# Reordering of the per-sequence step on GpSimd, ScalarE and VectorE: row routing, and the high/low split of expert weights

A Trainium2 kernel in raw Bass, reviewed for correctness before it was run.

## The reference

~~~python
import numpy as np
import jax
import jax.numpy as jnp
def _softmax(x, axis=-1):
    return jax.nn.softmax(x, axis=axis)
def _gelu(x):
    return jax.nn.gelu(x, approximate=True)
def _silu(x):
    return jax.nn.silu(x)
def _sigmoid(x):
    return jax.nn.sigmoid(x)
def _layernorm(x, axis=-1, eps=1e-05):
    m = jnp.mean(x, axis=axis, keepdims=True)
    v = jnp.var(x, axis=axis, keepdims=True)
    return (x - m) / jnp.sqrt(v + eps)
def _scatter_add(tgt, idx, src, axis=0):
    return tgt.at[idx].add(src)
def _segment_sum(src, seg, n):
    return jax.ops.segment_sum(src, seg, n)
kernel_name = 'mk_seq_postln_d1_jaxref_r8_65a276'
def setup_inputs(seed: int=0):
    np.random.seed(seed)
    _w = jnp.asarray
    def _L0_attn_setup():
        import jax, jax.numpy as jnp
        import numpy as np
        B_SZ, SEQ, D_MODEL = (2, 64, 128)
        EXPAND, HEAD_DIM = (2, 64)
        D_INNER = EXPAND * D_MODEL
        N_HEADS = D_INNER // HEAD_DIM
        D_STATE = 64
        EPS = 1e-06
        PROJ_DIM = 2 * D_INNER + 2 * N_HEADS * D_STATE + N_HEADS
        def _rope(x, theta):
            x0, x1 = (x[..., 0::2], x[..., 1::2])
            c, s = (jnp.cos(theta), jnp.sin(theta))
            y = jnp.stack([x0 * c - x1 * s, x0 * s + x1 * c], axis=-1)
            return y.reshape(x.shape)
        key = jax.random.key(seed)
        k = jax.random.split(key, 5)
        return {'hidden': jax.random.normal(k[0], (B_SZ, SEQ, D_MODEL), jnp.float32), 'W_in': 0.02 * jax.random.normal(k[1], (D_MODEL, PROJ_DIM), jnp.float32), 'dt_bias': 0.5 * jax.random.normal(k[2], (N_HEADS,), jnp.float32), 'A_log': 0.5 * jax.random.normal(k[3], (N_HEADS,), jnp.float32), 'norm_weight': jnp.ones((D_INNER,), jnp.float32), 'W_out': 0.02 * jax.random.normal(k[4], (D_INNER, D_MODEL), jnp.float32)}
    _L0_attn_in = _L0_attn_setup()
    def _L0_ffn_setup():
        import jax, jax.numpy as jnp
        import numpy as np
        D_MODEL = 128
        D_FF = 512
        N_EXP = 8
        TOP_K = 2
        def _gelu(x):
            return jax.nn.gelu(x, approximate=False)
        key = jax.random.key(seed)
        ks = jax.random.split(key, 12)
        s = 0.02
        return {'x': jax.random.normal(ks[0], (4, 256, D_MODEL), dtype=jnp.float32), 'shared_w1': jax.random.normal(ks[1], (D_MODEL, D_FF), dtype=jnp.float32) * s, 'shared_b1': jnp.zeros((D_FF,), jnp.float32), 'shared_w2': jax.random.normal(ks[2], (D_FF, D_MODEL), dtype=jnp.float32) * s, 'shared_b2': jnp.zeros((D_MODEL,), jnp.float32), 'router_w': jax.random.normal(ks[3], (D_MODEL, N_EXP), dtype=jnp.float32) * s, 'router_b': jnp.zeros((N_EXP,), jnp.float32), 'exp_w1': jax.random.normal(ks[4], (N_EXP, D_MODEL, D_FF), dtype=jnp.float32) * s, 'exp_b1': jnp.zeros((N_EXP, D_FF), jnp.float32), 'exp_w2': jax.random.normal(ks[5], (N_EXP, D_FF, D_MODEL), dtype=jnp.float32) * s, 'exp_b2': jnp.zeros((N_EXP, D_MODEL), jnp.float32)}
    _L0_ffn_in = _L0_ffn_setup()
    _d = {'L0_attn_hidden': _L0_attn_in['hidden'], 'L0_attn_W_in': _L0_attn_in['W_in'], 'L0_attn_dt_bias': _L0_attn_in['dt_bias'], 'L0_attn_A_log': _L0_attn_in['A_log'], 'L0_attn_norm_weight': _L0_attn_in['norm_weight'], 'L0_attn_W_out': _L0_attn_in['W_out'], 'L0_ffn_shared_w1': _L0_ffn_in['shared_w1'], 'L0_ffn_shared_b1': _L0_ffn_in['shared_b1'], 'L0_ffn_shared_w2': _L0_ffn_in['shared_w2'], 'L0_ffn_shared_b2': _L0_ffn_in['shared_b2'], 'L0_ffn_router_w': _L0_ffn_in['router_w'], 'L0_ffn_router_b': _L0_ffn_in['router_b'], 'L0_ffn_exp_w1': _L0_ffn_in['exp_w1'], 'L0_ffn_exp_b1': _L0_ffn_in['exp_b1'], 'L0_ffn_exp_w2': _L0_ffn_in['exp_w2'], 'L0_ffn_exp_b2': _L0_ffn_in['exp_b2']}
    _x0 = _d['L0_attn_hidden']
    _d['L0_attn_hidden'] = jax.random.normal(jax.random.fold_in(jax.random.key(seed), 1), (8, 256, 128), dtype=_x0.dtype)
    del _x0
    return _d
def reference(L0_attn_hidden, L0_attn_W_in, L0_attn_dt_bias, L0_attn_A_log, L0_attn_norm_weight, L0_attn_W_out, L0_ffn_shared_w1, L0_ffn_shared_b1, L0_ffn_shared_w2, L0_ffn_shared_b2, L0_ffn_router_w, L0_ffn_router_b, L0_ffn_exp_w1, L0_ffn_exp_b1, L0_ffn_exp_w2, L0_ffn_exp_b2):
    def _L0_attn_ref(hidden, W_in, dt_bias, A_log, norm_weight, W_out):
        import jax, jax.numpy as jnp
        import numpy as np
        B_SZ, SEQ, D_MODEL = (2, 64, 128)
        EXPAND, HEAD_DIM = (2, 64)
        D_INNER = EXPAND * D_MODEL
        N_HEADS = D_INNER // HEAD_DIM
        D_STATE = 64
        EPS = 1e-06
        PROJ_DIM = 2 * D_INNER + 2 * N_HEADS * D_STATE + N_HEADS
        def _rope(x, theta):
            x0, x1 = (x[..., 0::2], x[..., 1::2])
            c, s = (jnp.cos(theta), jnp.sin(theta))
            y = jnp.stack([x0 * c - x1 * s, x0 * s + x1 * c], axis=-1)
            return y.reshape(x.shape)
        b, l, _ = hidden.shape
        proj = hidden @ W_in
        hn = N_HEADS * D_STATE
        z = proj[..., :D_INNER]
        xr = proj[..., D_INNER:2 * D_INNER].reshape(b, l, N_HEADS, HEAD_DIM)
        Bm = proj[..., 2 * D_INNER:2 * D_INNER + hn].reshape(b, l, N_HEADS, D_STATE)
        Cm = proj[..., 2 * D_INNER + hn:2 * D_INNER + 2 * hn].reshape(b, l, N_HEADS, D_STATE)
        dt = jax.nn.softplus(proj[..., -N_HEADS:] + dt_bias)
        A = -jnp.exp(A_log)
        alpha = jnp.exp(dt * A)
        beta = 0.5 * dt * alpha
        gamma = 0.5 * dt
        half = D_STATE // 2
        inv_freq = 1.0 / 10000.0 ** (jnp.arange(half, dtype=jnp.float32) / half)
        theta = jnp.cumsum(dt, axis=1)[..., None] * inv_freq
        Bm = _rope(Bm, theta)
        Cm = _rope(Cm, theta)
        Bp = jnp.pad(Bm[:, :-1], ((0, 0), (1, 0), (0, 0), (0, 0)))
        xp = jnp.pad(xr[:, :-1], ((0, 0), (1, 0), (0, 0), (0, 0)))
        tl = lambda t: jnp.moveaxis(t, 1, 0)
        xs = (tl(xr), tl(Bm), tl(Cm), tl(Bp), tl(xp), tl(alpha), tl(beta), tl(gamma))
        h0 = jnp.zeros((b, N_HEADS, D_STATE, HEAD_DIM), hidden.dtype)
        def step(h, inp):
            x_t, B_t, C_t, Bprev, xprev, a, bt, g = inp
            h = a[..., None, None] * h + bt[..., None, None] * jnp.einsum('bhn,bhp->bhnp', Bprev, xprev) + g[..., None, None] * jnp.einsum('bhn,bhp->bhnp', B_t, x_t)
            y = jnp.einsum('bhn,bhnp->bhp', C_t, h)
            return (h, y)
        _, ys = jax.lax.scan(step, h0, xs)
        y = jnp.moveaxis(ys, 0, 1).reshape(b, l, D_INNER)
        y = y * jax.nn.silu(z)
        rms = jnp.sqrt(jnp.mean(y * y, axis=-1, keepdims=True) + EPS)
        y = y / rms * norm_weight
        return y @ W_out
    def _L0_ffn_ref(x, shared_w1, shared_b1, shared_w2, shared_b2, router_w, router_b, exp_w1, exp_b1, exp_w2, exp_b2):
        import jax, jax.numpy as jnp
        import numpy as np
        D_MODEL = 128
        D_FF = 512
        N_EXP = 8
        TOP_K = 2
        def _gelu(x):
            return jax.nn.gelu(x, approximate=False)
        leading = x.shape[:-1]
        d = x.shape[-1]
        xf = x.reshape(-1, d)
        T = xf.shape[0]
        h_shared = _gelu(xf @ shared_w1 + shared_b1) @ shared_w2 + shared_b2
        logits = xf @ router_w + router_b
        routing = jax.nn.softmax(logits, axis=-1)
        sel_w, sel_idx = jax.lax.top_k(routing, TOP_K)
        sel_w = sel_w / (jnp.sum(sel_w, axis=-1, keepdims=True) + 1e-09)
        combine = jnp.zeros((T, N_EXP), routing.dtype)
        combine = combine.at[jnp.arange(T)[:, None], sel_idx].add(sel_w)
        residual = jnp.zeros_like(xf)
        for e in range(N_EXP):
            h = _gelu(xf @ exp_w1[e] + exp_b1[e])
            y = h @ exp_w2[e] + exp_b2[e]
            residual = residual + combine[:, e:e + 1] * y
        out = h_shared + residual
        return out.reshape(*leading, d)
    x = L0_attn_hidden
    x = _layernorm(x + _L0_attn_ref(x, L0_attn_W_in, L0_attn_dt_bias, L0_attn_A_log, L0_attn_norm_weight, L0_attn_W_out), axis=-1)
    x = _layernorm(x + _L0_ffn_ref(x, L0_ffn_shared_w1, L0_ffn_shared_b1, L0_ffn_shared_w2, L0_ffn_shared_b2, L0_ffn_router_w, L0_ffn_router_b, L0_ffn_exp_w1, L0_ffn_exp_b1, L0_ffn_exp_w2, L0_ffn_exp_b2), axis=-1)
    return x
_drawn_inputs = setup_inputs
def setup_inputs(seed=0):
    import zlib
    import numpy as np
    out = dict(_drawn_inputs(seed))
    spreads = {'L0_attn_norm_weight': (1.0, 0.2),
     'L0_ffn_shared_b1': (0.0, 0.362),
     'L0_ffn_shared_b2': (0.0, 0.1),
     'L0_ffn_router_b': (0.0, 0.1),
     'L0_ffn_exp_b1': (0.0, 0.486),
     'L0_ffn_exp_b2': (0.0, 0.1)}
    factors = {}
    for name, (base, spread) in spreads.items():
        noise = np.random.default_rng([zlib.crc32(name.encode()), seed]).standard_normal(out[name].shape)
        drawn = base * np.exp(spread * noise) if base else spread * noise
        out[name] = jnp.asarray(drawn.astype(out[name].dtype))
    for name, factor in factors.items():
        out[name] = (out[name] * factor).astype(out[name].dtype)
    return out
~~~

## The kernel before

This version passed the check below.

Parts that the change does not touch are left out, as marked.

~~~python
from contextlib import ExitStack
import numpy as np
import concourse.bass as bass
from concourse import mybir
ALU = mybir.AluOpType
ACT = mybir.ActivationFunctionType
F32 = mybir.dt.float32
F16 = mybir.dt.float16
I32 = mybir.dt.int32
U32 = mybir.dt.uint32
AX_X = mybir.AxisListType.X
P = 128
NSEQ, L = 8, 256
T = NSEQ * L
NT = T // P
H, HD = 4, 64
HALF = 32
DI = H * HD
FF, NE = 512, 8
FC = FF // P
TS = 256
NR = 2 * T // TS + NE - 1
NS0 = 4
NU = NR + T // TS
LOOP0, LOOP1 = NS0 + 2, NS0 + (NR - 3) // 2 * 2
NSEL, NPOS = 15, 7
RW = P + 4
NROW = NE * T + TS
FILL = 10
CH = 512
NCH = T // CH
Z0, X0, B0, C0, DT0 = 0, DI, 2 * DI, 3 * DI, 4 * DI
RMS_EPS, LN_EPS = 1e-6, 1e-5
MAGIC = 12582912.0
TURN = 6.283185005187988
WS = 256.0
FAR = 1e30
def build(nc, hidden, w_in, w_dt, dt_bias, a_log, norm_w, w_out, inv_freq, w1, w2, b1, b2,
          router_w, router_b, xg, yk, out):
    ctx = ExitStack()
    with ctx:
        def sb(name, shape, dt=F32):
            return ctx.enter_context(nc.sbuf_tensor(name, shape, dt))
        def sem(name):
            return ctx.enter_context(nc.semaphore(name))
# ... lines 46 to 75 left out
        U = sb("U", [P, 4, L])
        V = sb("V", [P, 4, L])
        R = sb("R", [P, 4, L])
        Bm = sb("Bm", [P, H, 2, L])
        D = sb("D", [P, H, 3, P])
        E = sb("E", [P, H, 3, P])
# ... lines 82 to 96 left out
        LR = sb("LR", [P, 6 * NE])
# ... lines 98 to 155 left out
        ps = ctx.enter_context(nc.psum_tensor("ps", [P, 8, 512], F32))
# ... lines 157 to 266 left out
        NVEC = 8
# ... lines 268 to 316 left out
        def _(pool):
# ... lines 318 to 338 left out
                    allow_small_or_imprecise_dtypes=True).then_inc(s_cst, 1)
            gp.iota(part0[:, :], pattern=[[T, NE]], base=0, channel_multiplier=0,
                    allow_small_or_imprecise_dtypes=True).then_inc(s_cst, 1)
            gp.iota(cnt[:, 0, :], pattern=[[T, NE]], base=0, channel_multiplier=0,
                    allow_small_or_imprecise_dtypes=True).then_inc(s_cst, 1)
            gp.iota(iotaR[:, :, :], pattern=[[1, NR + 1], [0, NE]], base=0, channel_multiplier=0,
                    allow_small_or_imprecise_dtypes=True).then_inc(s_cst, 1)
            gp.iota(hid[:, :, P:RW], pattern=[[2 * P, NT], [0, RW - P]], base=0, channel_multiplier=2,
                    allow_small_or_imprecise_dtypes=True).then_inc(s_cst, 1)
            gp.memset(one16[:, :], 1.0).then_inc(s_cst, 1)
            pool.wait_ge(s_dt, 4)
            gp.tensor_copy(sc1[:, T - 1:T], dt[:, T - 1:T]).then_inc(s_gs, 1)
            gp.tensor_tensor(sc1[:, 0:T - 1], dt[:, 0:T - 1], dt[:, 1:T], ALU.add).then_inc(s_gs, 1)
            def rotate(b):
                pool.wait_ge(s_uv, 2 * b + 2)
                if not isinstance(b, int) or b > 0:
                    pool.wait_ge(s_S, b)
                    pool.wait_ge(s_bm, 4 * b)
                gp.tensor_tensor(R[:, 0::2, :], U[:, 0::2, :], V[:, 1::2, :], ALU.subtract).then_inc(s_rope, 1)
                gp.tensor_tensor(R[:, 1::2, :], V[:, 0::2, :], U[:, 1::2, :], ALU.add).then_inc(s_rope, 1)
            def distances(b):
                for j in range(2):
                    if j == 1:
                        pool.wait_ge(s_D, 2 * b + 2)
                    elif not isinstance(b, int) or b > 0:
                        pool.wait_ge(s_Em, 2 * b)
                    else:
                        pool.wait_ge(s_rat, 5)
                    gp.tensor_tensor(DI0[:, j, :, :], ident[:, :].rearrange("p (o t) -> p o t", o=1).broadcast_to([P, H, P]),
                                     nratio[:, bass.ds(2 * b + j, 1), :].rearrange("p o h -> p h o").broadcast_to([P, H, P]),
                                     ALU.mult).then_inc(s_di, 1)
                for j in range(2):
                    gp.affine_select(out=D[:, :, 2 * j, :], in_=D[:, :, 2 * j, :], compare_op=ALU.is_ge,
                                     fill=FAR, base=0, pattern=[[0, H], [1, P]],
                                     channel_multiplier=-1).then_inc(s_Dm, 1)
            def diagonal(b):
                pool.wait_ge(s_E, 4 * b + 4)
                pool.wait_ge(s_di, 2 * b + 2)
                for j in range(2):
                    gp.tensor_tensor(E[:, :, 2 * j, :], E[:, :, 2 * j, :], DI0[:, j, :, :],
                                     ALU.subtract).then_inc(s_Em, 1)
            def rms_rows(b):
                pool.wait_ge(s_ssq, 2 * b + 2)
                if not isinstance(b, int) or b > 0:
                    pool.wait_ge(s_x1p, 2 * b)
                gp.tensor_tensor(rms[:, :], ssq[:, :], epsr[:, :], ALU.add).then_inc(s_rm, 1)
                pool.wait_ge(s_rm, 2 * b + 1)
                gp.tensor_tensor(rms[:, :], rms[:, :], half[:, 0:2], ALU.pow).then_inc(s_rm, 1)
            def ln_rows(b):
                pool.wait_ge(s_mv, 2 * b + 2)
                if not isinstance(b, int) or b > 0:
                    pool.wait_ge(s_x1, 2 * b)
                gp.tensor_tensor(rstd[:, :], mv[:, :, 1], epsl[:, 0:2], ALU.add).then_inc(s_rstd, 1)
                pool.wait_ge(s_rstd, 2 * b + 1)
                gp.tensor_tensor(rstd[:, :], rstd[:, :], half[:, 0:2], ALU.pow).then_inc(s_rstd, 1)
            def low_part(b):
                pool.wait_ge(s_x1h, b + 1)
                gp.tensor_tensor(x1l[:, bass.ts(b, L)], x1Tb[:, :], x1h[:, bass.ts(b, L)], ALU.subtract).then_inc(s_x1l, 1)
            def wait_for_dma(signal, count):
                if not isinstance(count, int):
                    count = pool.snap(count)
                    pool.wait_ge(s_cst, 14)
                pool.wait_ge(signal, count)
            def route_rows(b):
                if isinstance(b, int) and b == 0:
                    pool.wait_ge(s_fill, 16 * (NROW // (P * FILL)))
                pool.wait_ge(s_rows, 2 * b + 2)
                pool.wait_ge(s_pos, NPOS * (b + 1))
                gp.tensor_tensor(rows[:, 1, :, P:RW], rows[:, 1, :, P:RW], ones[:, 0:2 * (RW - P)].rearrange("p (j f) -> p j f", j=2),
                                 ALU.add).then_inc(s_row1, 1)
                wait_for_dma(s_row1, b + 1)
                for c in range(2):
                    for j in range(2):
                        gp.indirect_dma_start(
                            out=xg, out_offset=bass.IndirectOffsetOnAxis(ap=posu[:, 2 * c + j:2 * c + j + 1], axis=0),
                            in_=rows[:, c, j, :], in_offset=None).then_inc(s_xg, 16)
            def step(k):
                if live(k, -1):
                    rms_rows(k - 1)
                if live(k, 1):
                    rotate(k + 1)
                    distances(k + 1)
                if live(k, -1):
                    ln_rows(k - 1)
                if live(k, 1):
                    diagonal(k + 1)
                if live(k, -1):
                    low_part(k - 1)
                if live(k, -3):
                    route_rows(k - 3)
            steps(pool, step)
            def unit(n, par):
                if routed(n):
                    r = n - NS0
                    pool.wait_ge(s_y, n + 1)
                    if not isinstance(r, int) or r > 0:
                        pool.wait_ge(s_carry, r)
                    gp.tensor_tensor(carry[:, :], ones[:, 0:2], ones[:, 0:2], ALU.mult).then_inc(s_carry, 1)
                    for s in range(2):
                        gp.indirect_dma_start(
                            out=yk, out_offset=bass.IndirectOffsetOnAxis(ap=idc[:, par, s:s + 1], axis=0),
                            in_=yr[:, par, s, :], in_offset=None,
                            bounds_check=2 * T - 1, oob_is_err=False).then_inc(s_yk[par], 16)
                else:
                    i = shared_index(n)
                    pool.wait_ge(s_y, n + 1)
                    gp.tensor_tensor(acc[:, 2 * i:2 * i + 2, :], acc[:, 2 * i:2 * i + 2, :], hid[:, 2 * i:2 * i + 2, 0:P],
                                     ALU.add).then_inc(s_ax, 1)
            units(pool, unit)
            for c in range(NCH):
                pool.wait_ge(s_wk, 9)
                if c > 0:
                    pool.wait_ge(s_c, 5 * c)
                pool.wait_ge(s_ytk[c], 16)
                gp.tensor_tensor(wy2[:, :, :], ytk[c][:, :, 1, :],
                                 wk[:, 7, 4 * c:4 * c + 4].rearrange("p (n o) -> p n o", o=1).broadcast_to([P, 4, P]),
                                 ALU.mult).then_inc(s_wy2, 1)
                pool.wait_ge(s_fmv, 4 * c + 4)
                if c > 0:
                    pool.wait_ge(s_fin, 4 * c)
                gp.tensor_tensor(frs[:, :], fmv[:, :, 1], epsl[:, :], ALU.add).then_inc(s_frs, 1)
                pool.wait_ge(s_frs, 2 * c + 1)
                gp.tensor_tensor(frs[:, :], frs[:, :], half[:, :], ALU.pow).then_inc(s_frs, 1)
        @block.scalar
        def _(act):
            ac = nc.scalar
            act.dma_start(wdt[:, :], w_dt).then_inc(s_w, 16)
            act.dma_start(win[:, :], w_in).then_inc(s_w, 16)
            act.dma_start(vecs[:, 0:1], dt_bias).then_inc(s_vec, 16)
            act.dma_start(vecs[:, 1:2], inv_freq).then_inc(s_vec, 16)
            act.dma_start(vecs[:, 2:6], a_log).then_inc(s_vec, 16)
            act.dma_start(vecs[:, 6:8], norm_w).then_inc(s_vec, 16)
            act.dma_start(wout[:, :, :], w_out.rearrange("(c p) d -> p c d", p=P)).then_inc(s_vec, 16)
            act.dma_start(rw[:, :], router_w).then_inc(s_rw, 16)
            act.dma_start(rb[:, :], router_b).then_inc(s_rw, 16)
            act.dma_start(b1a[:, :, :], b1).then_inc(s_rw, 16)
            act.dma_start(b2a[:, :, :], b2).then_inc(s_rw, 16)
            act.wait_ge(s_vec, 80)
            ac.activation(vecs[:, 8:12], vecs[:, 2:6], ACT.Exp).then_inc(s_A, 1)
            act.wait_ge(s_dtp, 4)
            ac.activation(sc1[:, :], dtb, ACT.Abs, bias=vecs[:, 0:1]).then_inc(s_abs, 1)
            act.wait_ge(s_abs, 1)
            ac.activation(sc2[:, :], sc1[:, :], ACT.Exp, scale=-1.0).then_inc(s_abs, 1)
            act.wait_ge(s_abs, 2)
            for q in range(4):
                ac.activation(sc2[:, q * 512:(q + 1) * 512], sc2[:, q * 512:(q + 1) * 512], ACT.Ln,
                              bias=1.0).then_inc(s_abs, 1)
            act.wait_ge(s_tab, 3)
            ac.activation(sinT[:, :], sc2[:, :], ACT.Sin, scale=-TURN).then_inc(s_sin, 1)
            ac.activation(cosT[:, :], sc2[:, :], ACT.Abs).then_inc(s_absr, 1)
            act.wait_ge(s_absr, 1)
            act.wait_ge(s_Aneg, 2)
            ac.activation(cosT[:, :], cosT[:, :], ACT.Sin, scale=-TURN, bias=vecs[:, 12:13]).then_inc(s_cos, 1)
            def next_tile(b):
                if not isinstance(b, int) or b > 0:
                    act.wait_ge(s_zx, 2 * b)
                    act.wait_ge(s_bc, b)
                ac.copy(hTb[:, :], hidT[:, bass.ts(b, L)]).then_inc(s_hTb, 1)
            def gate(b, j):
                act.wait_ge(s_zx, 2 * b + j + 1)
                if not isinstance(b, int) or b > 0:
                    act.wait_ge(s_sz, 2 * b + j - 1)
                ac.activation(th[:, j, :], Zb[:, 0:DI], ACT.Tanh, scale=0.5).then_inc(s_th, 1)
            def mask(b):
                act.wait_ge(s_rope, 2 * b + 2)
                if not isinstance(b, int) or b > 0:
                    act.wait_ge(s_S, b)
                else:
                    act.wait_ge(s_cst, 7)
                for h in range(H):
                    rows = slice(HALF * h, HALF * h + HALF)
                    ac.copy(Bm[rows, h, :, :], R[rows, 0:2, :]).then_inc(s_bm, 1)
            def exponentials(b):
                act.wait_ge(s_Dm, 2 * b + 2)
                if not isinstance(b, int) or b > 0:
                    act.wait_ge(s_P, 2 * b)
                for h in range(H):
                    ac.activation(E[:, h, :, :], D[:, h, :, :], ACT.Exp, scale=vecs[:, 2 + h:3 + h]).then_inc(s_E, 1)
            def squares(b):
                act.wait_ge(s_yg, b + 1)
                if not isinstance(b, int) or b > 0:
                    act.wait_ge(s_rm, 2 * b)
                for j in range(2):
                    ac.activation(sq[:, :], yg[:, j, :], ACT.Square, scale=DI ** -0.5, accum_out=ssq[:, j:j + 1]).then_inc(s_ssq, 1)
                    act.wait_ge(s_ssq, 2 * b + j + 1)
            def copy_yT(b):
                act.wait_ge(s_yT, b + 1)
                ac.copy(yT[:, :, :, :].rearrange("p j c t -> p (j c t)"), Mb).then_inc(s_yTc, 1)
            def copy_x1T(b):
                act.wait_ge(s_x1T, b + 1)
                if not isinstance(b, int) or b > 0:
                    act.wait_ge(s_x1l, b)
                ac.copy(x1Tb[:, :], Mb[:, 0:L]).then_inc(s_x1Tb, 1)
                act.wait_ge(s_x1Tb, b + 1)
                ac.copy(x1h[:, bass.ts(b, L)], x1Tb[:, :]).then_inc(s_x1h, 1)
            def keep_rows(b):
                act.wait_ge(s_x1, 2 * b + 2)
                ac.copy(hid[:, bass.ds(2 * b, 2), 0:P], x1[:, :, :]).then_inc(s_xrow, 1)
            def lay_rows(b):
                act.wait_ge(s_xrow, b + 1)
                if isinstance(b, int) and b == 0:
                    act.wait_ge(s_cst, 14)
                else:
                    act.wait_ge(s_xg, 64 * b)
                for c in range(2):
                    ac.copy(rows[:, c, :, :], hid[:, bass.ds(2 * b, 2), :]).then_inc(s_rows, 1)
            def split_high(e):
                act.wait_ge(s_A, 1)
                act.wait_ge(s_we, 32 * e + 32)
                dst1 = ws1[:, 0, :] if is_shared(e) else w1h[:, bass.ds(e, 1), :].rearrange("p o f -> p (o f)")
                raw1 = w1r[:, bass.ds(e % 2, 1), :].rearrange("p o f -> p (o f)")
                raw2 = w2r[:, bass.ds(e % 2, 1), :].rearrange("p o (c d) -> p (o c) d", c=FC)
                ac.mul(dst1, raw1, WS).then_inc(s_wh, 1)
                ac.mul(w2p[:, bass.ds(e, 1), :, 0, :].rearrange("p o c d -> p (o c) d"), raw2, WS).then_inc(s_wh, 1)
            def step(k):
                if live(k, 1):
                    next_tile(k + 1)
                if live(k, -1):
                    squares(k - 1)
                    copy_yT(k - 1)
                if live(k, 1):
                    gate(k + 1, 0)
                    mask(k + 1)
                    gate(k + 1, 1)
                    exponentials(k + 1)
                if live(k, -1):
                    copy_x1T(k - 1)
                    keep_rows(k - 1)
                if live(k, -3):
                    lay_rows(k - 3)
                if live(k, 0) or k == NE:
                    split_high(k)
            act.wait_ge(s_tkc, 12)
            steps(act, step)
            act.wait_ge(s_sel, NSEL * NSEQ)
            ac.activation(ex[:, :, :], dall[:, :, :], ACT.Exp).then_inc(s_ex, 1)
            ac.activation(wk[:, 0, :], r2all[:, :], ACT.Exp).then_inc(s_ex, 1)
            def x_high(n, par):
                r = n - NS0
                if isinstance(r, int) and r == 0:
                    act.wait_ge(s_tb, 13)
                if not isinstance(r, int) or r > 1:
                    act.wait_ge(s_g, 4 * n - 4)
                e = act.value_load(tabs[0:1, 0, bass.ds(r, 1)], min_val=0, max_val=NE - 1)
                ac.copy(bcur[:, par, :], b1a[:, bass.ds(e, 1), :].rearrange("p o f -> p (o f)")).then_inc(s_bc1, 1)
                act.wait_ge(s_turn, r + 1)
                if not isinstance(r, int) or r > 1:
                    act.wait_ge(s_h, 2 * n - 2)
                ac.copy(xh[:, par, :], ps[:, 6 + par, 0:TS]).then_inc(s_xh, 1)
            def gelu(n, par):
                for f in range(FC):
                    if f == 0 and (not isinstance(n, int) or n > 1):
                        act.wait_ge(s_gl, 2 * n - 2)
                    if f == 0 and routed(n):
                        act.wait_ge(s_bc1, n - NS0 + 1)
                    if f % 2 == 0:
                        act.wait_ge(s_h, 2 * n + f // 2 + 1)
                    bias = bcur[:, par, f:f + 1] if routed(n) else b1a[:, NE, f:f + 1]
                    ac.activation(g[:, par, f * TS:(f + 1) * TS], ps[:, 2 * par + f // 2, (f % 2) * TS:(f % 2 + 1) * TS],
                                  ACT.Gelu, scale=1.0 / WS, bias=bias).then_inc(s_g, 1)
            def low_half(n, par):
                act.wait_ge(s_O, n + 1)
                if not isinstance(n, int) or n > 1:
                    act.wait_ge(s_y, n - 1)
                ac.mul(tmp[:, par, :, :], Ob[par][:, :, 1, :], 1.0 / WS).then_inc(s_ob, 1)
            gelu(0, 0)
            gelu(1, 1)
            def unit(n, par):
                if has(n + 3) and routed(n + 3):
                    x_high(n + 3, 1 - par)
                if has(n + 2):
                    gelu(n + 2, par)
                low_half(n, par)
            units(act, unit)
            for c in range(NCH):
                act.wait_ge(s_fnm, c + 1)
                for q in range(4):
                    ac.activation(acc[:, 4 * c + q, :], acc[:, 4 * c + q, :], ACT.Identity, scale=frs[:, q:q + 1],
                                  bias=fnm[:, q:q + 1]).then_inc(s_fin, 1)
        @block.vector
        def _(dve):
            v = nc.vector
            for q in range(4):
                dve.wait_ge(s_hT, q + 1)
                v.tensor_copy(hidT[:, 512 * q:512 * q + 512], ps[:, q, :]).then_inc(s_hTc, 1)
            dve.wait_ge(s_vec, 80)
            dve.wait_ge(s_A, 1)
            v.tensor_scalar(vecs[:, 2:6], vecs[:, 8:12], -1.0, None, ALU.mult).then_inc(s_Aneg, 1)
            v.memset(vecs[:, 12:13], float(np.pi / 2)).then_inc(s_Aneg, 1)
            for c in range(2):
                v.tensor_scalar(wout[:, c, :], wout[:, c, :], vecs[:, 6 + c:7 + c], None, ALU.mult).then_inc(s_wo, 1)
            dve.wait_ge(s_rw, 64)
            v.tensor_scalar(b2p[:, :, 0, :], b2a[:, :, :], WS, None, ALU.mult).then_inc(s_b2, 1)
            dve.wait_ge(s_b2, 1)
            v.scalar_tensor_tensor(out=b2p[:, :, 1, :], in0=b2a[:, :, :], scalar=WS, in1=b2p[:, :, 0, :],
                                   op0=ALU.mult, op1=ALU.subtract).then_inc(s_b2, 1)
            dve.wait_ge(s_abs, 1)
            v.tensor_scalar(dt[:, :], dtb, vecs[:, 0:1], 0.0, ALU.add, ALU.max).then_inc(s_mx, 1)
            dve.wait_ge(s_mx, 1)
            for q in range(4):
                dve.wait_ge(s_abs, 3 + q)
                w = slice(q * 512, (q + 1) * 512)
                v.tensor_tensor(dt[:, w], dt[:, w], sc2[:, w], ALU.add).then_inc(s_dt, 1)
            dve.wait_ge(s_cst, 3)
            for b in range(NSEQ):
                dve.wait_ge(s_dt, b // 2 + 1)
                w = slice(b * L, (b + 1) * L)
                v.tensor_tensor_scan(cum[:, w], ones[:, :], dt[:, w], 0.0, ALU.mult, ALU.add).then_inc(s_cum, 1)
            dve.wait_ge(s_cum, NSEQ)
            v.tensor_scalar(sinT[:, :], cum[:, :], vecs[:, 1:2], float(1 / (2 * np.pi)), ALU.mult, ALU.mult).then_inc(s_tab, 1)
            dve.wait_ge(s_tab, 1)
# ... lines 650 to 741 left out
                    cols = slice(2 * NE, 6 * NE)
                    dve.wait_ge(s_rk, NSEQ)
                v.tensor_copy(LR[:, cols], Mb[:, L + cols.start:L + cols.stop]).then_inc(s_lgc, 1)
            def positions(b):
                dve.wait_ge(s_lgc, b + 2)
                if isinstance(b, int) and b == 0:
                    dve.wait_ge(s_cst, 14)
                else:
                    dve.wait_ge(s_pos, NPOS * b)
                n = NPOS * b
                v.tensor_tensor(pos[:, 0, :], LR[:, 2 * NE:3 * NE], cnt[:, 0, :], ALU.add).then_inc(s_pos, 1)
                v.tensor_tensor(cnt[:, 1, :], LR[:, 4 * NE:5 * NE], cnt[:, 0, :], ALU.add).then_inc(s_pos, 1)
                dve.wait_ge(s_pos, n + 2)
                v.tensor_tensor(pos[:, 1, :], LR[:, 3 * NE:4 * NE], cnt[:, 1, :], ALU.add).then_inc(s_pos, 1)
                v.tensor_tensor(cnt[:, 0, :], LR[:, 5 * NE:6 * NE], cnt[:, 1, :], ALU.add).then_inc(s_pos, 1)
                dve.wait_ge(s_pos, n + 3)
                v.tensor_tensor(pq[:, :, :, :], o12[:, :, :, :], pos[:, :, :].rearrange("p (o j) e -> p o j e", o=1)
                                .broadcast_to([P, 2, 2, NE]), ALU.mult).then_inc(s_pos, 1)
                dve.wait_ge(s_pos, n + 5)
                v.tensor_reduce(pf[:, :], pq[:, :, :, :].rearrange("p c j e -> p (c j) e"), AX_X, ALU.add).then_inc(s_pos, 1)
                dve.wait_ge(s_pos, n + 6)
                if not isinstance(b, int) or b > 0:
                    dve.wait_ge(s_xg, 64 * b)
                v.tensor_copy(posu[:, :], pf[:, :]).then_inc(s_pos, 1)
            def row2(i):
                return rr[:, i, :].rearrange("p (j o) -> p j o", o=1).broadcast_to([P, 2, NE])
            def choose(b):
                n = NSEL * b
                dve.wait_ge(s_lgc, b + 1)
                v.tensor_tensor(lg[:, :, :], LR[:, 0:2 * NE].rearrange("p (j e) -> p j e", j=2),
                                rb[:, :].rearrange("p (o e) -> p o e", o=1).broadcast_to([P, 2, NE]), ALU.add).then_inc(s_sel, 1)
                dve.wait_ge(s_sel, n + 1)
                v.tensor_reduce(rr[:, 0, :], lg[:, :, :], AX_X, ALU.max).then_inc(s_sel, 1)
                dve.wait_ge(s_sel, n + 2)
                v.tensor_tensor(dS[:, :, :], lg[:, :, :], row2(0), ALU.subtract).then_inc(s_sel, 1)
                dve.wait_ge(s_sel, n + 3)
                v.scalar_tensor_tensor(out=q1[:, :, :], in0=dS[:, :, :], scalar=0.0, in1=im8[:, :, :],
                                       op0=ALU.is_equal, op1=ALU.mult).then_inc(s_sel, 1)
                dve.wait_ge(s_sel, n + 4)
                v.tensor_reduce(rr[:, 1, :], q1[:, :, :], AX_X, ALU.min).then_inc(s_sel, 1)
                dve.wait_ge(s_sel, n + 5)
                v.tensor_tensor(o12[:, 0, :, :], im8[:, :, :], row2(1), ALU.is_equal).then_inc(s_sel, 1)
                dve.wait_ge(s_sel, n + 6)
                v.scalar_tensor_tensor(out=d2[:, :, :], in0=o12[:, 0, :, :], scalar=-3e38, in1=dS[:, :, :],
                                       op0=ALU.mult, op1=ALU.add).then_inc(s_sel, 1)
                dve.wait_ge(s_sel, n + 7)
                v.tensor_reduce(rr[:, 2, :], d2[:, :, :], AX_X, ALU.max).then_inc(s_sel, 1)
                dve.wait_ge(s_sel, n + 8)
                v.tensor_tensor(q2[:, :, :], d2[:, :, :], row2(2), ALU.is_equal).then_inc(s_sel, 1)
                dve.wait_ge(s_sel, n + 9)
                v.tensor_tensor(q3[:, :, :], q2[:, :, :], im8[:, :, :], ALU.mult).then_inc(s_sel, 1)
                dve.wait_ge(s_sel, n + 10)
                v.tensor_reduce(rr[:, 3, :], q3[:, :, :], AX_X, ALU.min).then_inc(s_sel, 1)
                dve.wait_ge(s_sel, n + 11)
                v.tensor_tensor(o12[:, 1, :, :], im8[:, :, :], row2(3), ALU.is_equal).then_inc(s_sel, 1)
                dve.wait_ge(s_sel, n + 12)
                if not isinstance(b, int) or b > 0:
                    dve.wait_ge(s_rk, b)
                v.tensor_tensor(chosen[:, :, :], o12[:, 0, :, :], o12[:, 1, :, :], ALU.add).then_inc(s_sel, 1)
                v.tensor_copy(dall[:, bass.ds(2 * b, 2), :], dS[:, :, :]).then_inc(s_sel, 1)
                v.tensor_copy(r2all[:, bass.ds(2 * b, 2)], rr[:, 2, :]).then_inc(s_sel, 1)
            def split_low(e):
                dve.wait_ge(s_wh, 2 * e + 2)
                dst1 = ws1[:, 1, :] if is_shared(e) else w1l[:, bass.ds(e, 1), :].rearrange("p o f -> p (o f)")
                hi1 = ws1[:, 0, :] if is_shared(e) else w1h[:, bass.ds(e, 1), :].rearrange("p o f -> p (o f)")
                raw1 = w1r[:, bass.ds(e % 2, 1), :].rearrange("p o f -> p (o f)")
                raw2 = w2r[:, bass.ds(e % 2, 1), :].rearrange("p o (c d) -> p (o c) d", c=FC)
                w2e = w2p[:, bass.ds(e, 1), :, :, :].rearrange("p o c l d -> p (o c) l d")
                v.scalar_tensor_tensor(out=dst1, in0=raw1, scalar=WS, in1=hi1,
                                       op0=ALU.mult, op1=ALU.subtract).then_inc(s_wl, 1)
                v.scalar_tensor_tensor(out=w2e[:, :, 1, :], in0=raw2, scalar=WS, in1=w2e[:, :, 0, :],
                                       op0=ALU.mult, op1=ALU.subtract).then_inc(s_wl, 1)
            def step(k):
                if live(k, -2) or live(k, -3):
                    keep_logits(k)
                if live(k, -3):
                    positions(k - 3)
                if live(k, -2):
                    choose(k - 2)
                if live(k, 0):
                    weigh(k)
                if live(k, 1):
                    turn(k + 1)
                    distances(k + 1)
                if live(k, -1):
                    norm(k - 1)
                if live(k, 1):
                    gate(k + 1, 0)
                if live(k, 0):
                    gated(k)
                if live(k, 1):
                    gate(k + 1, 1)
                if live(k, -1):
                    norm_out(k - 1)
                if live(k, 0) or k == NE:
                    split_low(k)
            dve.wait_ge(s_fill, 16 * (NROW // (P * FILL)))
            dve.wait_ge(s_cst, 14)
            steps(dve, step)
            dve.wait_ge(s_pos, NPOS * NSEQ)
            v.tensor_tensor(tb[:, 0, :], cnt[:, 0, :], part0[:, :], ALU.subtract).then_inc(s_tb, 1)
            dve.wait_ge(s_tb, 1)
            v.tensor_scalar(tb[:, 1, :], tb[:, 0, :], 1.0 / TS, (TS - 1.0) / TS - 0.5 + 0.5 / TS, ALU.mult, ALU.add).then_inc(s_tb, 1)
            dve.wait_ge(s_tb, 2)
            v.tensor_scalar(tb[:, 2, :], tb[:, 1, :], MAGIC, None, ALU.add).then_inc(s_tb, 1)
            dve.wait_ge(s_tb, 3)
            v.tensor_scalar(tb[:, 3, :], tb[:, 2, :], MAGIC, None, ALU.subtract).then_inc(s_tb, 1)
            dve.wait_ge(s_tb, 4)
            v.tensor_tensor_scan(tb[:, 4, :], ones[:, 0:NE], tb[:, 3, :], 0.0, ALU.mult, ALU.add).then_inc(s_tb, 1)
            dve.wait_ge(s_tb, 5)
            m = NE - 1
            v.tensor_tensor(tg[:, :, 0:m], iotaR[:, :, 0:m],
                            tb[:, 4, 0:m].rearrange("p (o e) -> p o e", o=1).broadcast_to([P, NR + 1, m]), ALU.is_ge).then_inc(s_tb, 1)
            dve.wait_ge(s_tb, 6)
            v.tensor_reduce(tr[:, 0, :], tg[:, :, 0:m], AX_X, ALU.add).then_inc(s_tb, 1)
            v.tensor_tensor(tg2[:, :, 0:m], tg[:, :, 0:m],
                            tb[:, 3, 0:m].rearrange("p (o e) -> p o e", o=1).broadcast_to([P, NR + 1, m]), ALU.mult).then_inc(s_tb, 1)
            dve.wait_ge(s_tb, 8)
            v.tensor_reduce(tr[:, 1, :], tg2[:, :, 0:m], AX_X, ALU.add).then_inc(s_tb, 1)
            dve.wait_ge(s_tb, 9)
            v.tensor_tensor(tr[:, 2, :], iotaR[:, :, 0], tr[:, 1, :], ALU.subtract).then_inc(s_tb, 1)
            dve.wait_ge(s_tb, 10)
            v.tensor_scalar(tr[:, 3, :], tr[:, 2, :], float(T // TS), float(TS), ALU.min, ALU.mult).then_inc(s_tb, 1)
            dve.wait_ge(s_tb, 11)
            v.scalar_tensor_tensor(out=tabs[:, 1, :], in0=tr[:, 0, :], scalar=float(T), in1=tr[:, 3, :],
                                   op0=ALU.mult, op1=ALU.add).then_inc(s_tb, 1)
            v.tensor_copy(tabs[:, 0, :], tr[:, 0, :]).then_inc(s_tb, 1)
            dve.wait_ge(s_ex, 2)
            v.tensor_reduce(wk[:, 1, :], ex[:, :, :], AX_X, ALU.add).then_inc(s_wk, 1)
            dve.wait_ge(s_wk, 1)
            v.reciprocal(wk[:, 2, :], wk[:, 1, :]).then_inc(s_wk, 1)
            dve.wait_ge(s_wk, 2)
            v.tensor_tensor(wk[:, 3, :], wk[:, 2, :], wk[:, 0, :], ALU.mult).then_inc(s_wk, 1)
            dve.wait_ge(s_wk, 3)
            v.tensor_tensor(wk[:, 4, :], wk[:, 2, :], wk[:, 3, :], ALU.add).then_inc(s_wk, 1)
            dve.wait_ge(s_wk, 4)
            v.tensor_scalar(wk[:, 5, :], wk[:, 4, :], 1e-9, None, ALU.add).then_inc(s_wk, 1)
            dve.wait_ge(s_wk, 5)
            v.reciprocal(wk[:, 6, :], wk[:, 5, :]).then_inc(s_wk, 1)
            dve.wait_ge(s_wk, 6)
            v.tensor_tensor(wk[:, 1, :], wk[:, 2, :], wk[:, 6, :], ALU.mult).then_inc(s_wk, 1)
            v.tensor_tensor(wk[:, 7, :], wk[:, 3, :], wk[:, 6, :], ALU.mult).then_inc(s_wk, 1)
            dve.wait_ge(s_wk, 8)
            v.tensor_copy(wk[:, 4, :], wk[:, 1, :]).then_inc(s_wk, 1)
            def x_low(n, par):
                r = n - NS0
                dve.wait_ge(s_xh, r + 1)
                if not isinstance(r, int) or r > 1:
                    dve.wait_ge(s_h, 2 * n - 2)
                v.tensor_tensor(xl[:, par, :], ps[:, 6 + par, 0:TS], xh[:, par, :], ALU.subtract).then_inc(s_xl, 1)
                v.tensor_copy(idall[:, bass.ds(r, 1), :].rearrange("p o s -> p (o s)"), xt[:, par, :, P]).then_inc(s_ida, 1)
            def low(n, par):
                for q in range(2):
                    w = slice(2 * q * TS, 2 * (q + 1) * TS)
                    if q == 0 and (not isinstance(n, int) or n > 1):
                        dve.wait_ge(s_O, n - 1)
                    dve.wait_ge(s_g, 4 * n + 2 * q + 2)
                    v.tensor_copy(gh[:, par, w], g[:, par, w]).then_inc(s_gh, 1)
                    dve.wait_ge(s_gh, 2 * n + q + 1)
                    v.tensor_tensor(gl[:, par, w], g[:, par, w], gh[:, par, w], ALU.subtract).then_inc(s_gl, 1)
            def result(n, par):
                if routed(n):
                    r = n - NS0
                    if not isinstance(r, int) or r > 1:
                        dve.wait_ge(s_yk[par], 16 * (r - par))
                    v.tensor_copy(idc[:, par, :], idall[:, bass.ds(r, 1), :].rearrange("p o s -> p (o s)")).then_inc(s_id2, 1)
                    dve.wait_ge(s_id2, r + 1)
                    dst = yr[:, par, :, :]
                else:
                    i = shared_index(n)
                    dst = acc[:, 2 * i:2 * i + 2, :]
                dve.wait_ge(s_ob, n + 1)
                v.scalar_tensor_tensor(out=dst, in0=Ob[par][:, :, 0, :], scalar=1.0 / WS, in1=tmp[:, par, :, :],
                                       op0=ALU.mult, op1=ALU.add).then_inc(s_y, 1)
            dve.wait_ge(s_rope, 2 * NSEQ)
# ... lines 917 to 1172 left out
def kernel(**inputs):
# ... lines 1174 to 1180 left out
    arrays = {
# ... lines 1182 to 1188 left out
        "inv_freq": np.tile(inv, H).reshape(P, 1),
# ... lines 1190 to 1198 left out
    for name, x in arrays.items():
        x = np.ascontiguousarray(x)
        feed[f"in_{name}"] = x
        args.append(nc.dram_tensor(f"in_{name}", x.shape, mybir.dt.from_np(x.dtype), kind="ExternalInput").ap())
    xg = nc.dram_tensor("routed_rows", (NROW, RW), F32, kind="Internal").ap()
    yk = nc.dram_tensor("routed_results", (2 * T, P), F32, kind="Internal").ap()
    out = nc.dram_tensor("out_0", (T, P), F32, kind="ExternalOutput").ap()
# ... lines 1206 to 1209 left out
~~~

## The change

The attention pass runs as a software pipeline in which step k handles several sequences at different stages. The change issues the scatter of routed rows near the start of GpSimd's step, so that the indirect DMAs start before the rotation and distance work. It also has ScalarE form the high half of expert k+1's weights one step ahead, so that VectorE can form the low half of expert k early in step k without waiting.

~~~diff
--- before.py
+++ after.py
@@ -414,8 +414,10 @@
                             in_=rows[:, c, j, :], in_offset=None).then_inc(s_xg, 16)
             def step(k):
                 if live(k, -1):
                     rms_rows(k - 1)
+                if live(k, -3):
+                    route_rows(k - 3)
                 if live(k, 1):
                     rotate(k + 1)
                     distances(k + 1)
                 if live(k, -1):
@@ -423,10 +425,8 @@
                 if live(k, 1):
                     diagonal(k + 1)
                 if live(k, -1):
                     low_part(k - 1)
-                if live(k, -3):
-                    route_rows(k - 3)
             steps(pool, step)
             def unit(n, par):
                 if routed(n):
                     r = n - NS0
@@ -565,10 +565,10 @@
                     copy_x1T(k - 1)
                     keep_rows(k - 1)
                 if live(k, -3):
                     lay_rows(k - 3)
-                if live(k, 0) or k == NE:
-                    split_high(k)
+                if live(k, 1) or k == NE - 1:
+                    split_high(k + 1)
             act.wait_ge(s_tkc, 12)
             steps(act, step)
             act.wait_ge(s_sel, NSEL * NSEQ)
             ac.activation(ex[:, :, :], dall[:, :, :], ACT.Exp).then_inc(s_ex, 1)
@@ -817,8 +817,10 @@
                 if live(k, -3):
                     positions(k - 3)
                 if live(k, -2):
                     choose(k - 2)
+                if live(k, 0) or k == NE:
+                    split_low(k)
                 if live(k, 0):
                     weigh(k)
                 if live(k, 1):
                     turn(k + 1)
@@ -832,10 +834,8 @@
                 if live(k, 1):
                     gate(k + 1, 1)
                 if live(k, -1):
                     norm_out(k - 1)
-                if live(k, 0) or k == NE:
-                    split_low(k)
             dve.wait_ge(s_fill, 16 * (NROW // (P * FILL)))
             dve.wait_ge(s_cst, 14)
             steps(dve, step)
             dve.wait_ge(s_pos, NPOS * NSEQ)
~~~

## The check

The check is the build for the chip, then a run in the instruction-level simulator with its race detector on. The run must end, and the outputs must be finite and agree with the reference within bounds. The ways it can end:

A. it passes
B. a data race: two accesses to the same memory (SBUF, PSUM or DRAM) that nothing orders, a PSUM bank conflict among them
C. a semaphore race: a wait that different increments can meet, or an increment or clear that is not ordered with a wait and can change what the wait sees
D. deadlock or hang: instructions wait on each other for ever, whether the build finds the cycle, the simulator stops, or the run times out
E. NaN or inf turns up in an output or on the way
F. wrong values: finite, but they differ from the reference by more than the check allows
G. a read of memory that was never written or still holds another tile's data, or an access out of bounds
H. the build refuses the kernel: no space, an operand or instruction that the hardware rules do not allow, or a check of the builder such as low-precision accumulation
I. the chip stops the program with an error

## The review, before the run

The work done per sequence and per expert is unchanged. What moves is each engine's program order, so the main risk is a wait that now stands ahead of the work its producer needs. `live` and `steps` are not shown. From their use, `live(k, d)` tests that k+d is a valid sequence, and all three engines walk the same k.

**Weight split, counts.** `split_high(k + 1)` under `live(k, 1) or k == NE - 1` gives e = 0..7 at k = -1..6 and e = 8 at k = 7. That is nine calls as before, so `s_wh` still ends at 18. `split_low(k)` still covers e = 0..8.

**Weight split, order.** `split_low(k)` waits `s_wh >= 2k+2`. ScalarE now reaches that count at the end of step k-1, and nothing there needs VectorE's step k. For example, `keep_rows(k-2)` needs `norm_out(k-2)`, which is in VectorE's step k-1. This move looks safe.

**Raw weight slots.** `w1r` and `w2r` alternate on `e % 2`. Expert k+1 reuses the slot of expert k-1, whose `split_low` is in VectorE's step k-1. `split_high` still waits `s_we >= 32*e+32`. The loads' own waits are not shown, but they rest on semaphores and the change leaves them alone. `w1h`, `w1l` and `w2p` are indexed per expert. Aliasing of `ws1` or `w2p` with prologue buffers cannot be excluded from the visible text, so a small chance of a race remains.

**`route_rows`, data.** `rows` is written by `lay_rows`, incremented in place on GpSimd, then read by the scatters. `s_rows`, `s_row1` and `s_xg` order these as before. `posu` is guarded by `s_pos` and `s_xg`.

**`route_rows`, position: the place that deserves the least trust.** On GpSimd, step k is now `rms_rows(k-1)`, `route_rows(k-3)`, `rotate(k+1)`, `distances(k+1)` and the rest. `route_rows(b)` blocks on `pool.wait_ge(s_rows, 2 * b + 2)`. The visible producer of `s_rows` is ScalarE's `lay_rows(b)`, two increments per sequence, which exactly matches that count.

ScalarE's step k still runs `next_tile(k+1)`, `squares(k-1)`, `copy_yT(k-1)`, `gate(k+1, 0)`, `mask(k+1)`, `gate(k+1, 1)`, `exponentials(k+1)`, `copy_x1T`, `keep_rows`, and only then `lay_rows(k-3)`. `mask(b)` waits `act.wait_ge(s_rope, 2 * b + 2)`, and `s_rope` is raised only by GpSimd's `rotate(b)`. `exponentials(b)` likewise waits on `s_Dm`, which comes from GpSimd's `distances(b)`.

The first step with both k-3 and k+1 in range is k = 3:

- GpSimd passes `rms_rows(2)` and enters `route_rows(0)`. It waits for `s_rows >= 2` while `s_rows` is 0, with `rotate(4)` behind that wait.
- ScalarE passes `gate(4, 0)` and enters `mask(4)`. It waits for `s_rope >= 10`. After `rotate(0)` to `rotate(3)` the value is 8, and `lay_rows(0)` stands behind this wait.

Each engine waits for work queued behind the other's wait. The waits sit in two in-order instruction streams, so more time or buffers cannot break the cycle. VectorE then stops at `gate(4, 1)`, since ScalarE's second `Tanh` for sequence 4 never runs.

The old order was free of this. `route_rows(k-3)` came last, after `rotate(k+1)` and `distances(k+1)` had released ScalarE to reach `lay_rows(k-3)`. Hoisting the routing would also need `lay_rows` hoisted ahead of `mask` on ScalarE, or the routing delayed by a step. The diff does neither.

**Earlier steps.** For k = -1..2, `route_rows` is not live and the reordered engines can progress, so no earlier stop is visible. Numerics, shapes and operand rules are untouched.

Chances: A 2%, B 2%, C 1%, D 92%, E 0.5%, F 0.5%, G 1%, H 1%, I 0%.

Forecast: D

## The result

The version deadlocked.

~~~text
DeadlockException: Deadlock detected!
simulate(): machine quiescent with 5 timeline(s) still parked — deadlock:
  core 0 I-1879: parked on SemWait { wait: SyncWait { sync_type: semaphore, id: 129, ant_name: Some("s_th"), wait_mode: sem_ge_reg, wait_value: None, wait_reg: Some("DVE_tmp_1875") }, receive_overhead_ns: 11 }
  core 0 I-4267: parked on SemWait { wait: SyncWait { sync_type: semaphore, id: 177, ant_name: Some("s_wl"), wait_mode: sem_ge_reg, wait_value: None, wait_reg: Some("SP_tmp_85") }, receive_overhead_ns: 0 }
  core 0 I-4283: parked on SemWait { wait: SyncWait { sync_type: semaphore, id: 166, ant_name: Some("s_rows"), wait_mode: sem_ge_reg, wait_value: None, wait_reg: Some("Pool_tmp_371") }, receive_overhead_ns: 8 }
  core 0 I-4362: parked on SemWait { wait: SyncWait { sync_type: semaphore, id: 155, ant_name: Some("s_x1"), wait_mode: sem_ge_reg, wait_value: None, wait_reg: Some("PE_tmp_2846") }, receive_overhead_ns: 12 }
  core 0 I-869: parked on SemWait { wait: SyncWait { sync_type: semaphore, id: 134, ant_name: Some("s_rope"), wait_mode: sem_ge_reg, wait_value: None, wait_reg: Some("Activation_tmp_866") }, receive_overhead_ns: 4 }
  Core 0: ACT waits for PL, PL waits for ACT.
  The program has branches, so an instruction said to be still to come may never run.
  Core 0: ACT is stuck at I-869 (EventSemaphore, just before kernel.py:510): s_rope (Sem134) is 8 and must be >= 10. PL I-405 (TensorTensor, kernel.py:357) would add 1, but comes 14 instructions after I-4283, where PL is stuck; 1 more instruction would add to it.
  Core 0: PL is stuck at I-4283 (FusedRegOps, just before kernel.py:407): s_rows (Sem166) is 0 and must be >= 2. ACT I-910 (TensorCopy, kernel.py:544) would add 1, but comes 21 instructions after I-869, where ACT is stuck; 9 more instructions would add to it.
  Core 0: PE is stuck at I-4362 (FusedRegOps, just before kernel.py:1057): s_x1 (Sem155) is 4 and must be >= 6. DVE I-1897 (TensorScalarPtr, kernel.py:735) would add 1, but comes 6 instructions after I-1879, where DVE is stuck; 5 more instructions would add to it.
  Core 0: SP is stuck at I-4267 (FusedRegOps, just before kernel.py:281): s_wl (Sem177) is 8 and must be >= 10. DVE I-1742 (TensorScalarPtr, kernel.py:810) adds 1 on each pass of its loop, and DVE is stuck in that loop at I-1879; 5 more instructions would add to it.
[cut]
~~~

## The repair

A later version passed the same check. Against the failing version:

~~~diff
--- before.py
+++ after.py
@@ -547,31 +547,31 @@
                 act.wait_ge(s_we, 32 * e + 32)
                 dst1 = ws1[:, 0, :] if is_shared(e) else w1h[:, bass.ds(e, 1), :].rearrange("p o f -> p (o f)")
                 raw1 = w1r[:, bass.ds(e % 2, 1), :].rearrange("p o f -> p (o f)")
                 raw2 = w2r[:, bass.ds(e % 2, 1), :].rearrange("p o (c d) -> p (o c) d", c=FC)
                 ac.mul(dst1, raw1, WS).then_inc(s_wh, 1)
                 ac.mul(w2p[:, bass.ds(e, 1), :, 0, :].rearrange("p o c d -> p (o c) d"), raw2, WS).then_inc(s_wh, 1)
             def step(k):
                 if live(k, 1):
                     next_tile(k + 1)
+                if live(k, -3):
+                    lay_rows(k - 3)
                 if live(k, -1):
                     squares(k - 1)
                     copy_yT(k - 1)
                 if live(k, 1):
                     gate(k + 1, 0)
                     mask(k + 1)
                     gate(k + 1, 1)
                     exponentials(k + 1)
                 if live(k, -1):
                     copy_x1T(k - 1)
                     keep_rows(k - 1)
-                if live(k, -3):
-                    lay_rows(k - 3)
                 if live(k, 1) or k == NE - 1:
                     split_high(k + 1)
             act.wait_ge(s_tkc, 12)
             steps(act, step)
             act.wait_ge(s_sel, NSEL * NSEQ)
             ac.activation(ex[:, :, :], dall[:, :, :], ACT.Exp).then_inc(s_ex, 1)
             ac.activation(wk[:, 0, :], r2all[:, :], ACT.Exp).then_inc(s_ex, 1)
             def x_high(n, par):
                 r = n - NS0
~~~

## Which parts matter

Each of these was run through the same check:

- only the part of the repair at lines 556 to 556 (from `if live(k, -1):`) of the failing version: failed with a data race ("RaceCondition: Single-core race (core 0) / WRITE(rows) without proper synchronization with prior op READ(rows) that updates s_xg to 16, but this WRITE only waited on s_xg >= 0. The prior op is SDMA packets on SWDGE queue 0 (qPoolDynamic) engines 0,1,2,3,4,5,6,7,8,9,10,11,12,13,14,15 (#0 on engine 0). / Prior Instruction I-384 :  PL DMACopy out=[dt.float32@routed_rows_set:[[132, 16640], [1, 132]]] in=[dt.float32@rows_set:[[528, 128], [1, 132]], dt.uint32@posu_set:[[4, 128], [1, 1]], R[Pool_last_index_382]] queue=qPoolDynamic mode=Copy oob_is_err=True cce_")
- only the part of the repair at lines 567 to 568 (from `if live(k, -3):`) of the failing version: deadlocked, as before

## Why

**The fault.** The diff moved `route_rows(k - 3)` on GpSimd from the end of the step to just after `rms_rows(k - 1)`. That places it ahead of `rotate(k + 1)` and `distances(k + 1)`. ScalarE's `lay_rows(k - 3)`, which feeds it, stayed near the end of ScalarE's step, behind `mask(k + 1)` and `exponentials(k + 1)`.

The first step with sequences k-3 and k+1 both in range is k = 3.

- GpSimd (`PL`) runs, in order: `rms_rows(2)`, `route_rows(0)`, `rotate(4)`, `distances(4)`. `route_rows(0)` executes `pool.wait_ge(s_rows, 2 * b + 2)`, so it needs 2. The only visible producer is `lay_rows`, and it has not yet run for any sequence. The tool reports "s_rows (Sem166) is 0 and must be >= 2".
- ScalarE (`ACT`) runs, in order: `next_tile(4)`, `squares(2)`, `copy_yT(2)`, `gate(4, 0)`, `mask(4)`, and much later `lay_rows(0)`. `mask(4)` executes `act.wait_ge(s_rope, 2 * b + 2)`, so it needs 10. `rotate(0)` to `rotate(3)` gave two each. The tool reports "s_rope (Sem134) is 8 and must be >= 10".

The tool also gives the placement. The instruction that would raise `s_rope` "comes 14 instructions after I-4283, where PL is stuck". The one that would raise `s_rows` "comes 21 instructions after I-869, where ACT is stuck". Hence "ACT waits for PL, PL waits for ACT".

The other three parked engines are consequences:

- VectorE waits on `s_th`. ScalarE's `gate(4, 1)`, the next producer, stands behind `mask(4)`.
- PE waits for `s_x1` to reach 6. The tool places the instruction that would add to it 6 instructions after the point where VectorE is stuck.
- SP waits for `s_wl` to reach 10. The value 8 is four calls of `split_low`, e = 0 to 3. The fifth belongs to VectorE's step 4.

**The old order.** GpSimd ran `rotate(4)` and `distances(4)` before `route_rows(0)`. ScalarE could therefore pass `mask(4)` and `exponentials(4)` and reach `lay_rows(0)`.

**The repair.** It inserts `lay_rows(k - 3)` on ScalarE directly after `next_tile(k + 1)`, ahead of `mask(k + 1)`, and deletes the old call. `lay_rows(b)` needs `s_xrow >= b + 1`, which `keep_rows(b)` raises two ScalarE steps earlier. For b > 0 it also needs `s_xg >= 64 * b`, which comes from `route_rows(b - 1)` in the previous GpSimd step. Neither depends on GpSimd work in the current step, so the cycle is gone. This is a cure: each of the two waits now has a producer that can reach it.

**What the part runs show.**

- With the insertion alone, `lay_rows` is called twice per sequence. The reported failure is a race: a write of `rows` "only waited on s_xg >= 0" against a scatter of `rows` that "updates s_xg to 16". That scatter is one GpSimd has already issued, so the wait on `s_rows` in `route_rows` has been passed. The value 16 is the first scatter of `route_rows(0)`, which fits the kept second `lay_rows(0)` overwriting `rows` during the scatter. The insertion breaks the cycle, and the deletion is then needed to remove the duplicate writer.
- With the deletion alone, the only visible producer of `s_rows` disappears, and the run deadlocked, as before.

**Unrelated lines.** The moves of `split_high` and `split_low` are untouched by the repair and remain in the passing version. They were not run separately.

**Not settled.** VectorE's `gate` and PE's code are left out above, so the exact lines behind their stops are inferred. Putting `route_rows(k - 3)` back in its old place and keeping the weight-split moves should also work; not run.

## On a chip

Yes: these are real semaphore waits in in-order instruction streams, so the chip would stop in the same cycle and the execute would time out. This rests on the order of waits in the code and on the Trainium skill's "Debugging Trainium Hangs", which lists an unsatisfiable set of semaphore waits as a cause of hangs; no chip run is shown.

## The review in hindsight

The review was right in letter and cause. The deciding step was to write out both engines' order at k = 3, the first step where k-3 and k+1 are both in range, and to put numbers on the two waits. It gave `s_rows` 0 against 2 and `s_rope` 8 against 10, and the tool prints the same four values.

It also said that VectorE would stop because the second `Tanh` for sequence 4 never runs. The tool shows VectorE parked on `s_th`.

Its remark that hoisting the routing "would also need `lay_rows` hoisted ahead of `mask` on ScalarE" is the repair that passed. It judged the weight-split moves safe, and the passing version keeps them. No real flaw shows in the argument.

## What to carry to other kernels

When a wait is moved earlier in one engine's step, find the instruction that raises its semaphore. Then list every wait that stands ahead of that instruction on its own engine, and check that none of them needs, directly or through another engine, work now behind the moved wait. In a software pipeline, do this at the first step where all the stages involved are live, because earlier steps can pass. If the producer is moved too, check its own waits at the new place and delete its old call: here, in the run with the insertion alone, the leftover second call turned the deadlock into a data race.
